# A change to a kernel

A Trainium2 kernel in raw Bass. Each change is traced through the code before it is run; then its result is given, and at the end why.

## The inputs

The reference program's inputs, by name, type and shape:

~~~text
L0_attn_x: float32 [4, 1024, 128]
L0_attn_W_in: float32 [128, 512]
L0_attn_conv_w: float32 [256, 4]
L0_attn_conv_b: float32 [256]
L0_attn_W_xproj: float32 [256, 40]
L0_attn_W_dt: float32 [8, 256]
L0_attn_b_dt: float32 [256]
L0_attn_A_log: float32 [256, 16]
L0_attn_D: float32 [256]
L0_attn_W_out: float32 [256, 128]
L0_ffn_wg: float32 [128, 8]
L0_ffn_w1: float32 [8, 128, 512]
L0_ffn_b1: float32 [8, 512]
L0_ffn_w2: float32 [8, 512, 128]
L0_ffn_b2: float32 [8, 128]
L1_attn_Wq: float32 [128, 128]
L1_attn_Wk: float32 [128, 128]
L1_attn_Wv: float32 [128, 128]
L1_attn_Wo: float32 [128, 128]
L1_attn_Wf1: float32 [128, 8]
L1_attn_Wf2: float32 [8, 128]
L1_attn_Wg1: float32 [128, 8]
L1_attn_Wg2: float32 [8, 128]
L1_attn_norm_weight: float32 [128]
L1_ffn_phi_w: float32 [2048, 128]
L1_ffn_phi_b: float32 [2048]
L1_ffn_expert_w: float32 [64, 128, 128]
L1_ffn_expert_b: float32 [64, 128]
~~~

## The kernel

This version passes the check below. Parts that the changes do not touch are left out, as marked.

~~~python
from contextlib import ExitStack
import numpy as np
import concourse.bass as bass
from concourse import mybir
F32 = mybir.dt.float32
BF16 = mybir.dt.bfloat16
U32 = mybir.dt.uint32
ALU = mybir.AluOpType
ACT = mybir.ActivationFunctionType
AX = mybir.AxisListType.X
P = 128
CHUNK = 512
EPS = 1e-5
LOWEST = -3.0e38
BATCH, TIME, D = 4, 1024, 128
TOKENS = BATCH * TIME
TILES = TOKENS // P
PER_BATCH = TIME // P
# ... lines 19 to 21 left out
E, K, H = 8, 2, 512
# ... lines 23 to 33 left out
NEXP, PSLOT = 64, 32
SOFT = NEXP * PSLOT
ST = SOFT // P
EPT = P // PSLOT
NH = NEXP // 2
UNITS = 2 * TILES
RING = 4
HW = SOFT // 2
# ... lines 42 to 50 left out
SP = 4
# ... lines 52 to 62 left out
def build(nc, a, out, disp, ytok, bvals, vrows, lrows):
    with ExitStack() as ctx:
        def sb(name, shape, dt=F32):
            return ctx.enter_context(nc.sbuf_tensor(name, shape, dt))
        sems = {}
        def sem(name):
            if name not in sems:
                sems[name] = ctx.enter_context(nc.semaphore(name))
            return sems[name]
# ... lines 72 to 77 left out
        X = sb("X", [P, TILES, D])
        XN = sb("XN", [P, TILES, ROW])
        XT = sb("XT", [P, BATCH, CONV_PAD + TIME])
        ps = ctx.enter_context(nc.psum_tensor("ps", [P, 8, CHUNK], F32))
        loads = [[], []]
        def resident(name, shape, src, dt=F32):
            t = sb("c_" + name, shape, dt)
            full = t[tuple(slice(None) for _ in shape)]
            loads[name not in ("ident", "rev", "wg", "row_id")].append((full, src))
            return t
        ident = resident("ident", [P, P], a["k_ident"])
# ... lines 89 to 92 left out
        b2 = resident("b2", [P, E, D], a["L0_ffn_b2"].partition_broadcast(P))
# ... lines 94 to 101 left out
        phiT = sb("c_phiT", [P, SOFT])
# ... lines 103 to 108 left out
        Wfg1 = resident("Wfg1", [P, P], a["h_Wfg1"])
        Wfg2 = resident("Wfg2", [P, 2, D], a["h_Wfg2"])
        norm_w = resident("norm_w", [P, 1], a["h_norm_w"])
# ... lines 112 to 117 stand in the diff
        eps = sb("eps", [P, 1])
        zero = sb("zero", [P, ROW])
        diag_D = sb("diag_D", [P, DT, P])
        W_bc3 = sb("W_bc3", [P, DT, LOW])
        one_row = sb("one_row", [P, LOW], BF16)
        A_neg = sb("A_neg", [P, DT, DS])
        stats = sb("stats", [P, TILES, 6])
        ln_s = sb("ln_s", [P, 9, TILES])
        stage = sb("stage", [P, HALVES, CHUNK])
        ARENA = 120 * 256
        arena = sb("arena", [P, ARENA])
        class Cut:
            def __init__(self):
                self.at = 0
            def __call__(self, shape, dt=F32):
                n = int(np.prod(shape))
# ... lines 134 to 146 left out
        cut = Cut()
        cut.at = ARENA - 6 * P
        setup_at = cut.at
        tri_f = cut([P])
# ... lines 151 to 156 stand in the diff
        dtile = cut([EC, PER_CHUNK, ROW])
        dT = stage
        hT = cut([EC, HB, CHUNK])
# ... lines 160 to 175 left out
        cut = Cut()
# ... lines 177 to 182 left out
        BCs = cut([TOKENS], BF16)
# ... lines 184 to 188 left out
        cut.at = 0
# ... lines 190 to 196 left out
        cut = Cut()
# ... lines 198 to 202 left out
        cut.at = NEXP * D + ST * D
# ... lines 204 to 216 left out
        vb.append(cut([TIME]))
# ... lines 218 to 220 left out
        cut = Cut()
        We = cut([NEXP, D])
        Lc = cut([RING, HW])
        mxC = [cut([TILES, PSLOT])]
        eb_at = cut.at
        eb = cut([ST, D])
        Ed = cut([RING, HW])
        Dd = cut([RING, HW])
# ... lines 229 to 233 left out
        mxC.append(cut([TILES, PSLOT]))
        cut.at = NEXP * D
        Yt = cut([ST, D])
        Lt = [cut([SOFT])]
        cut.at = eb_at
        Ec_last = cut([ST, P])
        Ec = [cut([ST, P]) for _ in range(RING - 1)] + [Ec_last]
        slotX = cut([SOFT])
# ... lines 242 to 247 stand in the diff
        part = [b2[:, j, :] for j in range(2)]
        lnz = b2[:, 2, :]
        Rz = [b2[:, 3 + j, :] for j in range(3)]
        def pbank(i, n=1):
            return ps[:, i, :] if n == 1 else ps[:, i:i + n, :].rearrange("p a b -> p (a b)")
# ... lines 253 to 259 left out
        def over(t, n):
            return t.unsqueeze(2).to_broadcast([t.shape[0], t.shape[1], n])
# ... lines 262 to 273 left out
        def stored_rows(s, u):
            return 16 * (2 + (UNITS // RING + 1) * s + u // RING + 1)
        def value_rows_stored(g):
            return 16 * (3 + (UNITS // RING if g < RING else 0))
        def loaded_rows(s, t):
            return 16 * (1 + SCANS // NB + (TILES + HD * BATCH) // NB * s + t // NB + 1)
# ... lines 280 to 312 left out
        def _(sp_):
            def tokens_in(b):
                sp_.dma_start(X[:, PER_BATCH * b:PER_BATCH * (b + 1), :],
                              a["L0_attn_x"][b].rearrange("(j p) d -> p j d", p=P)).then_inc(sem(f"row_in{b}"), 16)
            def clear_wide(t, name):
                n = 8 * t.shape[1]
                sp_.dma_start(t.rearrange("(p a c) d -> p a (c d)", p=P, c=8),
                              blank[:, 0:n].unsqueeze(1).to_broadcast([P, SLOTS // P // 8, n])).then_inc(sem(name), 16)
# ... lines 321 to 328 left out
            def clear(t, name):
                width = t.shape[1]
                sp_.dma_start(t.rearrange("(p a) d -> p a d", p=P),
                              zero[:, 0:width].unsqueeze(1).to_broadcast([P, SLOTS // P, width])).then_inc(sem(name), 16)
            for dst, src in loads[1]:
                sp_.dma_start(dst, src).then_inc(sem("consts1"), 16)
            def experts(m, k):
# ... lines 336 to 349 left out
                def rows(chunk, c, turned):
# ... lines 351 to 363 left out
                for c in range(EC):
                    rows(c, c, 0)
# ... lines 366 to 372 left out
                for g in range(TILES // GROUP):
                    sp_.dma_start(yg[:, GROUP * g:GROUP * (g + 1), :, :], yv[:, GROUP * g:GROUP * (g + 1), :, :])\
                        .then_inc(sem(f"got{g}"), 16)
# ... lines 376 to 386 left out
            for g in range(SCANS):
# ... lines 388 to 390 left out
                sp_.dma_start(Bs[:, g % NB, :], bvals[n, TIME * b:TIME * (b + 1)].partition_broadcast(P)).then_inc(sem(f"row_in{g % NB}"), 16)
            sp_.wait_ge(sem("scan_sum"), SCANS)
            sp_.dma_start(phiT[:, :], a["h_phi_wT"]).then_inc(sem("consts1"), 16)
            stage_end(sp_, 2)
            sp_.wait_ge(sem("phi_ps"), 4)
# ... lines 396 to 411 stand in the diff
                    if t >= len(Lt):
                        sp_.wait_ge(sem("LT"), 2 * (TILES * s + t - len(Lt) + 1))
                    elif q in (1, 2):
                        sp_.wait_ge(sem("xns"), TILES * s + TILES // 2 * q)
                    elif q == 3:
                        sp_.wait_ge(sem("Ed"), UNITS * (s + 1))
                        sp_.wait_ge(sem("Es"), UNITS * (s + 1))
                        sp_.wait_ge(sem("mD"), UNITS * (s + 1))
# ... lines 420 to 425 stand in the diff
                    half = slice(CHUNK * h, CHUNK * (h + 1))
                    sp_.wait_ge(sem("v_s"), 2 * b + h + 1)
                    sp_.dma_start(vrows[b][:, half], v_s[:, b % 2, half]).then_inc(sem(f"got{2 * b + h}"), 16)
                for h in range(HALVES):
                    sp_.wait_ge(sem(f"got{2 * b + h}"), value_rows_stored(2 * b + h))
                rows_by_v = vrows[b].rearrange("(h v) t -> v h t", v=HD)
                for v in range(HD):
# ... lines 433 to 435 left out
                    sp_.dma_start(vb[n % NB], rows_by_v[v].unsqueeze(1).to_broadcast([HEADS, HD, TIME]))\
                        .then_inc(sem(f"row_in{n % NB}"), 16)
# ... lines 438 to 453 left out
        def _(pool):
# ... lines 455 to 493 left out
            def step_size(v):
                b, h = v // 2, v % 2
                pool.wait_ge(sem("sp3"), v + 1)
                for d in range(DT):
                    part = slice(CHUNK * d, CHUNK * (d + 1))
                    pool.tensor_tensor(dlt[d][:, b * TIME + CHUNK * h:b * TIME + CHUNK * (h + 1)], sp_relu[:, v % SP, part],
                                       sp_ln[:, v % SP, part], ALU.add).then_inc(sem("delta"), 1)
            def input_term(g):
                b, d, n = unit(g)
                hold(pool, sem("dtu"), g // DS + 1)
                hold(pool, sem(f"row_in{g % NB}"), 16 * (g // NB + 2))
                if g >= NW:
                    hold(pool, sem("scan_sum"), g + 1 - NW)
                pool.tensor_tensor(w[g % NW], dtu[:, g // DS % 2, :], Bs[:, g % NB, :], ALU.mult).then_inc(sem("scan_in"), 1)
            def output_term(g):
                hold(pool, sem("scan"), g + 1)
                hold(pool, sem("Cs"), g // 2 + 1)
                pool.tensor_tensor(w[g % NW], w[g % NW], Cs[:, g // 2 % 2, :], ALU.mult).then_inc(sem("term_pool"), 1)
# ... lines 512 to 526 left out
            def soft(s, k, beside=None):
                base = UNITS * s
                def normalise(u, r):
                    hold(pool, sem("rD"), u + 1)
                    if not below(u, RING):
                        hold(pool, sem("slotX"), u + 1 - RING)
                    pool.tensor_tensor(Dd[:, r, :].rearrange("p (n q) -> p n q", q=PSLOT),
                                       Ed[:, r, :].rearrange("p (n q) -> p n q", q=PSLOT),
                                       over(rD[:, r, :], PSLOT), ALU.mult).then_inc(sem("Dd"), 1)
                def shift(u, r):
# ... lines 537 to 539 left out
                    pool.tensor_tensor(Ed[:, r, PSLOT * NA:].rearrange("p (n q) -> p n q", q=PSLOT),
                                       Lc[:, r, PSLOT * NA:].rearrange("p (n q) -> p n q", q=PSLOT),
                                       over(mD[:, r, NA:], PSLOT), ALU.add).then_inc(sem("Es"), 1)
# ... lines 543 to 546 left out
                        if beside and r == 1 and below(i, 1):
                            beside()
                        if not below(RING * i + r, 2):
                            normalise(u - 2, (r - 2) % RING)
# ... lines 551 to 562 stand in the diff
                pool.wait_ge(sem(f"row_in{n % NB}"), 16 * (SCANS // NB + 2 + (TILES + n) // NB))
                if v == 0:
                    pool.wait_ge(sem("kq"), 4 * b + 2)
                if n == IN_COMBINE:
# ... lines 567 to 569 left out
                pool.tensor_tensor(kv[n % NKV], k_s[:, b % 2, :], vb[n % NB], ALU.mult).then_inc(sem("scan_in"), 1)
            def query_term(n):
# ... lines 572 to 574 left out
                pool.tensor_tensor(kv[n % NKV], kv[n % NKV], q_s[:, n // HD % 2, :], ALU.mult).then_inc(sem("term_pool"), 1)
            def heads(y):
                for h in range(HALVES):
# ... lines 578 to 580 left out
                    pool.tensor_tensor(nrm[:, h, :], og[:, y % 2, CHUNK * h:CHUNK * (h + 1)], rms[:, h, :], ALU.mult)\
# ... lines 582 to 598 left out
        def _(act):
            chain = Chain(act, "act_chain")
# ... lines 601 to 617 left out
            def ln_copies(n, b, h, bank):
                c = 2 * b + h
                if n in KEPT:
                    hold(act, sem("ln_x"), 8 * n + c + 1)
                    act.activation(XN[:, ds(4 * c, 4), 0:D], stage[:, h, :].rearrange("p (j d) -> p j d", d=D),
                                   ACT.Copy).then_inc(sem("ln_keep"), 1)
                hold(act, sem("ln_T"), 8 * n + c + 1)
                rows = P - 1 if n == 3 else P
                act.activation(XT[0:rows, ds(b, 1), CONV_PAD + CHUNK * h:CONV_PAD + CHUNK * (h + 1)].rearrange("p a t -> p (a t)"),
                               pbank(bank)[0:rows, :], ACT.Copy).then_inc(sem("ln_XT"), 1)
# ... lines 628 to 640 left out
            def first_taps(v, h):
                for d in range(DT):
# ... lines 643 to 645 left out
                    act.activation(cacc[:, d, :], tap(d, h, 0), ACT.Copy, scale=conv_w[:, d, 0:1]).then_inc(sem(f"tap{d}"), 1)
            def experts(m, k):
# ... lines 648 to 654 left out
                if m == 0:
                    act.wait_ge(sem("consts1"), 16 * len(loads[1]))
# ... lines 657 to 663 left out
                def evac_T(v, c):
                    hold(act, sem("d_T"), v + 1)
                    act.activation(dT[:, c, :], pbank(c), ACT.Copy).then_inc(sem("dT"), 1)
# ... lines 667 to 716 left out
            def low_rank(v, b, h):
                hold(act, sem("bc_ps"), v + 1)
                act.activation(BCs[0:96, ds(b * TIME + CHUNK * h, CHUNK)], pbank(6 + h)[0:96, :], ACT.Copy).then_inc(sem("dts"), 1)
                if below(v, 1):
                    act.wait_ge(sem("ones"), 8)
                act.activation(dts[0:LOW - 96, ds(b, 1), CHUNK * h:CHUNK * (h + 1)].rearrange("p a t -> p (a t)"),
                               pbank(6 + h)[96:LOW, :], ACT.Copy).then_inc(sem("dts"), 1)
# ... lines 724 to 739 left out
            def output_gate(g):
# ... lines 741 to 745 left out
                act.activation(Cs[:, g // 2 % 2, :], pbank(0, 2), ACT.Copy).then_inc(sem("Cs"), 1)
# ... lines 747 to 763 left out
            def soft(s, k, beside=None, ahead=None):
                base = UNITS * s
                def copy_xt(t, r):
                    if not below(t, 2):
                        hold(act, sem("L"), base + 2 * t - 2)
                    act.activation(xts[:, r, :], XT[:, ds(t // PER_BATCH, 1), ds(CONV_PAD + (P * t) % TIME, P)]
                                   .rearrange("p a t -> p (a t)"), ACT.Copy).then_inc(sem("xts"), 1)
                def copy_xn(t, r):
                    if not below(t, 2):
                        hold(act, sem("slotX"), base + 2 * t - 2)
                    act.activation(xns[:, r, :], XN[:, ds(t, 1), 0:D].rearrange("p a d -> p (a d)"),
                                   ACT.Copy).then_inc(sem("xns"), 1)
                def copy_L(u, r):
                    hold(act, sem("L"), base + u + 1)
                    if not below(u, RING):
                        hold(act, sem("Es"), base + u + 1 - RING)
                        hold(act, sem("mD"), base + u + 1 - RING)
                        hold(act, sem(f"got{r}"), stored_rows(s, 0) - 16 + 16 // RING * (u - r))
                    act.activation(Lc[:, r, :], pbank(2 * (r % 2), 2), ACT.Copy).then_inc(sem("Lc"), 1)
                def units(i):
                    last = isinstance(i, int) and i == UNITS // RING - 1
                    for r in range(RING):
# ... lines 786 to 802 left out
                        act.activation(Ed[:, r, PSLOT * NA:], Ed[:, r, PSLOT * NA:], ACT.Exp).then_inc(sem("Ed"), 1)
# ... lines 804 to 818 left out
                def slots_root(h):
                    act.wait_ge(sem("slot_v"), 2 * s + h + 1)
                    chain(act.activation(slotB[:, 1024 * h:1024 * (h + 1)], pbank(4 + 2 * h, 2), ACT.Ln, bias=eps[:, :]))
# ... lines 822 to 830 left out
                def exp_T(t, p):
# ... lines 832 to 834 left out
                        act.wait_ge(sem("Yt"), 4 * (s + 1))
                    if p == 0 and t >= RING:
                        act.wait_ge(sem("Y"), v + 1 - RING)
                    act.activation(Ec[t % RING][:, 8 * p:8 * (p + 1), :].rearrange("p a b -> p (a b)"), pbank(2 * p, 2), ACT.Exp)\
                        .then_inc(sem("Ec"), 1)
                def inverse_sum(t):
                    v = first + t
                    act.wait_ge(sem("total"), v + 1)
                    act.activation(lnz, pbank(4)[:, 0:P], ACT.Ln).then_inc(sem("lnz"), 1)
                    act.wait_ge(sem("lnz"), v + 1)
# ... lines 845 to 850 stand in the diff
                exp_T(0, 1)
                slots_root(0)
                slots_root(1)
                exp_T(1, 0)
# ... lines 855 to 873 left out
                act.activation(Wo[:, :], Wo[:, :], ACT.Copy, scale=norm_w[:, 0:1]).then_inc(sem("Wo_w"), 1)
# ... lines 875 to 885 left out
            def value_rows(x):
                if x >= 2:
                    act.preload_act_table(ACT.Sigmoid)
                for h in range(HALVES):
                    act.wait_ge(sem("v_ps"), 2 * x + h + 1)
                    if x >= 2:
                        act.wait_ge(sem(f"got{2 * (x - 2) + h}"), value_rows_stored(2 * (x - 2) + h))
                    act.activation(v_s[:, x % 2, CHUNK * h:CHUNK * (h + 1)], gla_bank(x, "v", h), ACT.Copy).then_inc(sem("v_s"), 1)
            def low_rows(x):
                for h in range(HALVES):
                    act.wait_ge(sem("low_ps"), 2 * x + h + 1)
                    act.activation(low[:, h, :], gla_bank(x, "low", h), ACT.Copy).then_inc(sem("low"), 1)
# ... lines 898 to 918 left out
            def forget_bank(b):
# ... lines 920 to 924 left out
                act.activation(pbank(0, 2), f_s, ACT.Copy).then_inc(sem("f_bank"), 1)
            def query_bank(b):
# ... lines 927 to 929 left out
                act.activation(pbank(2, 2), q_s[:, b % 2, :], ACT.Copy).then_inc(sem("q_bank"), 1)
# ... lines 931 to 1017 left out
        def _(dve):
            chain = Chain(dve, "dve_chain")
# ... lines 1020 to 1031 left out
            def ln_shift(n, c):
                dve.wait_ge(sem("ln_rstd"), 8 * n + c + 1)
                dve.scalar_tensor_tensor(ln_s[:, 0, 4 * c:4 * (c + 1)], ln_s[:, 4, 4 * c:4 * (c + 1)], -1.0,
                                         ln_s[:, 7, 4 * c:4 * (c + 1)], ALU.mult, ALU.mult).then_inc(sem("ln_shift"), 1)
# ... lines 1036 to 1069 left out
            def locate(m, r, q=0):
# ... lines 1071 to 1091 left out
                dve.tensor_tensor(put_at[:, TILES * q + PER_CHUNK * c0:TILES * q + PER_CHUNK * c1], slot[:, q, ts], far[:, q, ts],
                                  ALU.add).then_inc(sem("slots"), 1)
            def number_rows():
                chain(dve.tensor_copy(XN[:, :, D], row_id[:, :]))
# ... lines 1096 to 1101 left out
            for c in range(CHUNKS):
                if c % 2 == 0:
                    dve.wait_ge(sem(f"row_in{c // 2}"), 16)
                ln_statistics(0, c)
                if c == 1:
                    dve.wait_ge(sem("consts0"), 16 * len(loads[0]))
                    chain(dve.tensor_scalar(tri[:, :], tri_f, -1.0, None, ALU.add))
# ... lines 1109 to 1118 left out
            def derive():
                dve.wait_ge(sem("consts1"), 16 * len(loads[1]))
                for d in range(DT):
                    dve.tensor_scalar(diag_D[:, d, :], ident[:, :], D_skip[:, d:d + 1], None, ALU.mult)
                dve.tensor_copy(W_bc3[:, :, 96:96 + RANK], W_x[:, :, 0:RANK])
                dve.memset(W_bc3[:, :, 96 + RANK:97 + RANK], 0.0)
                dve.tensor_copy(W_bc3[:, :, 97 + RANK:LOW], W_x[:, :, RANK:RANK + DS])
                chain(dve.memset(one_row[:, :], 0.0))
# ... lines 1127 to 1132 stand in the diff
                d21, e2, den, gt1, gt2 = g1[4], g1[5], g1[6], g1[7], g1[8]
                ok = g64[1].rearrange("p (a b) -> p a b", b=TILES)
                dve.tensor_tensor(d21, g1[1], g1[0], ALU.subtract).then_inc(sem("gates"), 1)
                chain(dve.tensor_scalar(ok, place, CAP + 0.5, None, ALU.is_lt))
                dve.wait_ge(sem("g_exp"), m + 1)
                chain(dve.tensor_scalar(den, e2, 1.0, None, ALU.add))
                chain(dve.reciprocal(gt1, den))
                chain(dve.tensor_tensor(gt2, e2, gt1, ALU.mult))
                for q, g in enumerate((gt1, gt2)):
                    chain(dve.scalar_tensor_tensor(gate[:, q, :], g, 0.5, ok[:, q, :], ALU.mult, ALU.mult))
# ... lines 1143 to 1145 left out
                for g in range(TILES // PUT):
                    dve.wait_ge(sem(f"put{g}"), 16 * PUT * (K * m + 1))
                    ids = XN[:, PUT * g:PUT * (g + 1), D]
                    dve.tensor_scalar(ids, ids, 1.0, None, ALU.add).then_inc(sem("second"), 1)
                sbase = 16 * m
                def places(v, r, loaded, used):
                    rows = dtile[:, r % 2, :, D]
# ... lines 1153 to 1155 left out
                    dve.tensor_scalar(empty[:, r, :], rows, 0.5, FAR, ALU.is_lt, ALU.mult).then_inc(sem("empty"), 1)
                    dve.wait_ge(sem("empty"), v + 1)
                    dve.scalar_tensor_tensor(y_at[:, PER_CHUNK * r:PER_CHUNK * (r + 1)], rows, -1.0, empty[:, r, :], ALU.add, ALU.add)\
                        .then_inc(sem("y_at"), 1)
                def add_bias(n, r, e):
                    dve.wait_ge(sem("l2"), done(m, n))
                    dve.tensor_tensor(yo[:, r, :, :], pbank(6 + r % 2).rearrange("p (j d) -> p j d", d=D),
                                      b2[:, ds(e, 1), :].to_broadcast([P, PER_CHUNK, D]), ALU.add).then_inc(sem("y_out"), 1)
# ... lines 1164 to 1168 left out
                def chunks(i, first, last=False):
                    for r in range(YR):
                        p, c = r // 2, r % 2
                        v = sbase + 4 * i + r
                        for hb in (1, 3):
                            dve.wait_ge(sem("l1"), HB * v + hb + 1)
                            dve.tensor_scalar(hT[:, c, hb, :], pbank(2 + hb),
                                              b1[:, ds(2 * i + p, 1), hb:hb + 1].rearrange("p a b -> p (a b)"), 0.0,
                                              ALU.add, ALU.max).then_inc(sem("hT_dve"), 1)
# ... lines 1178 to 1207 left out
            def split_bc(v, b, h):
# ... lines 1209 to 1212 left out
                dve.tensor_tensor(bcf[0:96, :], pbank(6 + h)[0:96, :], S[0:96, :], ALU.subtract).then_inc(sem("bc_rest"), 1)
# ... lines 1214 to 1217 left out
                dve.tensor_tensor(S[64:96, :], bcf[64:96, :], bcm[64:96, :], ALU.subtract).then_inc(sem("BCs"), 1)
            def project(b, first):
                for h in range(HALVES):
                    v = 2 * b + h
                    for j in range(1, DCONV):
                        for d in range(DT):
                            dve.wait_ge(sem(f"tap{d}"), 3 * v + j)
                            dve.scalar_tensor_tensor(cacc[:, d, :], tap(d, h, j), conv_w[:, d, j:j + 1], cacc[:, d, :],
                                                     ALU.mult, ALU.add).then_inc(sem(f"conv{d}" if j == DCONV - 1 else f"tap{d}"), 1)
# ... lines 1227 to 1229 left out
            def magnitude(v):
# ... lines 1231 to 1236 left out
                dve.scalar_tensor_tensor(sp_ln[:, v % SP, :], sp_relu[:, v % SP, :], -2.0, x, ALU.mult, ALU.add).then_inc(sem("sp1"), 1)
# ... lines 1238 to 1247 left out
            def spread_steps_times_u(q):
# ... lines 1249 to 1251 left out
                dve.tensor_tensor(dtu[:, q % 2, :], pbank(0, 2), uc[:, d, b, :], ALU.mult).then_inc(sem("dtu"), 1)
# ... lines 1253 to 1257 left out
            def output_term(g):
                dve.wait_ge(sem("scan"), g + 1)
                dve.wait_ge(sem("bc"), g + 2)
                dve.tensor_tensor(w[g % NW], w[g % NW], pbank(0, 2), ALU.mult).then_inc(sem("term_dve"), 1)
            def gated(q):
                b, d = q // DT, q % DT
                dve.wait_ge(sem("scan_sum"), DS * (q + 1))
                dve.tensor_tensor(uc[:, d, b, :], pbank(6, 2), zs[:, d, b, :], ALU.mult).then_inc(sem("yz"), 1)
# ... lines 1266 to 1299 left out
            def soft(s, k, beside=None):
                base = UNITS * s
                def maxima(u, t, r):
                    dve.wait_ge(sem("Lc"), u + 1)
                    if not below(u, RING):
                        dve.wait_ge(sem("Es"), u + 1 - RING)
                    dve.tensor_reduce(mD[:, r, :], Lc[:, r, :].rearrange("p (n q) -> p n q", q=PSLOT), AX, ALU.max, negate=True)\
                        .then_inc(sem("mD"), 1)
                    dve.tensor_reduce(mxC[r % 2][:, ds(t, 1), :].rearrange("p a q -> p (a q)"),
                                      pbank(2 * (r % 2), 2).rearrange("p (n q) -> p q n", q=PSLOT), AX, ALU.max)\
                        .then_inc(sem("mxC"), 1)
                def sums(u, r):
                    dve.wait_ge(sem("Ed"), u + 1)
                    dve.tensor_reduce(sD[:, r, NA:], Ed[:, r, PSLOT * NA:].rearrange("p (n q) -> p n q", q=PSLOT), AX, ALU.add)\
# ... lines 1314 to 1316 left out
                def units(i):
                    for r in range(RING):
                        u = base + RING * i + r
                        maxima(u, 2 * i + r // 2, r)
                        if not below(RING * i + r, 1):
                            sums(u - 1, (r - 1) % RING)
                        if beside and r == 1 and below(i, 1):
                            beside()
# ... lines 1325 to 1331 stand in the diff
                                      ALU.max, ALU.min).then_inc(sem("clipped"), 1)
                for h in range(2):
                    dve.wait_ge(sem("slot_m"), 2 * s + h + 1)
                    dve.tensor_tensor(slotA[:, 1024 * h:1024 * (h + 1)], slotX[:, 1024 * h:1024 * (h + 1)], pbank(4 + 2 * h, 2),
                                      ALU.subtract).then_inc(sem("slot_c"), 1)
                first = TILES * s
# ... lines 1338 to 1346 stand in the diff
                        .then_inc(sem("C"), 1)
                def residual(t0, t1):
                    dve.wait_ge(sem("Y"), first + t1)
                    xb = X[:, t0:t1, :]
                    at = t0 % PER_CHUNK
                    dve.scalar_tensor_tensor(xb, token_bank(s, t0)[:, P * at:P * (at + t1 - t0)].rearrange("p (j d) -> p j d", d=D), 0.5,
                                             xb, ALU.mult, ALU.add).then_inc(sem("s_add"), 1)
# ... lines 1354 to 1358 left out
                def slot_scale(h):
                    dve.wait_ge(sem("slot_r"), 2 * s + h + 1)
                    dve.tensor_tensor(slotA[:, 1024 * h:1024 * (h + 1)], slotA[:, 1024 * h:1024 * (h + 1)],
                                      slotB[:, 1024 * h:1024 * (h + 1)], ALU.mult).then_inc(sem("slot_n"), 1)
                tree(0)
                slot_scale(0)
                slot_scale(1)
                tree(1)
                weigh(0)
# ... lines 1368 to 1374 stand in the diff
                for t in range(FIRST, TILES):
                    weigh(t - 2)
                    c, step = (t - PER_CHUNK - LAG) // PER_CHUNK, (t - PER_CHUNK - LAG) % PER_CHUNK
# ... lines 1378 to 1381 left out
                    tree(t)
# ... lines 1383 to 1397 left out
            def silu_kq(x, j):
                t, c = ((k_s, 1.0), (q_s, float(HD) ** -0.5))[j]
                for h in range(HALVES):
                    dve.wait_ge(sem("kq_sig"), 4 * x + 2 * j + h + 1)
                    dve.scalar_tensor_tensor(t[:, x % 2, CHUNK * h:CHUNK * (h + 1)], gla_bank(x, "kq"[j], h), c, sg[:, h, :], ALU.mult, ALU.mult)\
# ... lines 1403 to 1410 left out
            def query_term(n):
                dve.wait_ge(sem("scan"), SCANS + n + 1)
                dve.wait_ge(sem("q_bank"), n // HD + 1)
                dve.tensor_tensor(kv[n % NKV], kv[n % NKV], pbank(2, 2), ALU.mult).then_inc(sem("term_dve"), 1)
            def gated(y):
                dve.wait_ge(sem("scan_sum"), SCANS + HD * (y + 1))
                dve.tensor_tensor(og[:, y % 2, :], g_s[:, y % 2, :], pbank(4, 2), ALU.mult).then_inc(sem("og"), 1)
            def attended(c):
                dve.wait_ge(sem("a_out"), c + 1)
                xb = X[:, 4 * c:4 * (c + 1), :]
                dve.tensor_tensor(xb, xb, pbank(6 + c % 2).rearrange("p (j d) -> p j d", d=D), ALU.add).then_inc(sem("a_add"), 1)
# ... lines 1422 to 1476 left out
        def _(pe):
            pe.wait_ge(sem("ones"), 7)
            pe.wait_ge(sem("consts0"), 16 * len(loads[0]))
# ... lines 1480 to 1534 left out
            def experts(m, k):
# ... lines 1536 to 1587 left out
                def weigh(g):
                    pe.wait_ge(sem(f"got{g}"), 16 * (m + 1))
# ... lines 1590 to 1675 left out
            def add(g):
# ... lines 1677 to 1729 left out
            pe.wait_ge(sem("consts1"), 16 * (len(loads[1]) + 1))
# ... lines 1731 to 1734 left out
            def soft(s, k, beside=None):
                base = UNITS * s
                pe.wait_ge(sem("consts1"), 16 * (len(loads[1]) + 2))
                pe.wait_ge(sem("x_one"), 16 * (s + 1))
                def logits(u, t, r):
# ... lines 1740 to 1742 left out
                    if not below(u, 2):
                        pe.wait_ge(sem("Lc"), u - 1)
                        pe.wait_ge(sem("mxC"), u - 1)
# ... lines 1746 to 1749 left out
                def gather(u, t, r, start, stop):
# ... lines 1751 to 1757 left out
                    ins.then_inc(sem("slotX"), 1)
# ... lines 1759 to 1770 left out
                for r in range(RING):
                    gather(base + UNITS - RING + r, TILES - 2 + r // 2, r, False, r >= 2)
                for h in range(2):
                    pe.wait_ge(sem("clipped"), 2 * s + h + 1)
                    for c in range(2):
                        at = 1024 * h + CHUNK * c
                        ins = pe.matmul(pbank(4 + 2 * h + c), mean_w[:, :], slotX[:, at:at + CHUNK], start=True, stop=True)
                    ins.then_inc(sem("slot_m"), 1)
                def slot_squares(h):
                    pe.wait_ge(sem("slot_sq"), 2 * s + h + 1)
                    for c in range(2):
                        at = 1024 * h + CHUNK * c
# ... lines 1783 to 1801 stand in the diff
                    pe.wait_ge(sem("tree"), v + 1)
                    if v:
                        pe.wait_ge(sem("Rz"), v)
                    if t == 0:
                        pe.wait_ge(sem("slot_r"), 2 * s + 1)
                    if t == 1:
                        pe.wait_ge(sem("Yt"), 4 * s + 1)
                    pe.matmul(pbank(4)[:, 0:P], same_p[:, :], part[t % 2], start=True, stop=True).then_inc(sem("total"), 1)
                def combine(t):
                    v, c, at = first + t, t // PER_CHUNK, t % PER_CHUNK
                    if t == 0:
                        pe.wait_ge(sem("Yt"), 4 * (s + 1))
# ... lines 1814 to 1817 left out
                    pe.wait_ge(sem("C"), v + 1)
                    for j in range(ST):
                        ins = pe.matmul(token_bank(s, t)[:, P * at:P * (at + 1)], Ec[t % RING][:, j, :], Yt[:, j, :],
                                        start=(j == 0), stop=(j == ST - 1))
# ... lines 1822 to 1828 stand in the diff
                        for t in range(4):
                            for j in range(EPT):
                                n = EPT * (4 * g + t) + j
                                ins = pe.matmul(pbank(4 + g)[PSLOT * j:PSLOT * (j + 1), P * t:P * (t + 1)],
# ... lines 1833 to 1838 stand in the diff
                turn_logits(1)
                total(0)
                slot_outputs()
                turn_logits(2)
# ... lines 1843 to 1867 left out
            def values(x, halves=range(HALVES)):
                for h in halves:
                    if x == 0:
                        pe.wait_ge(sem("Ec"), 2 * TILES - 1)
# ... lines 1872 to 1879 left out
            def low_rank(x):
                for h in range(HALVES):
                    if x:
                        pe.wait_ge(sem("v_s"), 2 * x + h + 1)
                    else:
                        pe.wait_ge(sem("Ec"), 2 * TILES)
# ... lines 1886 to 1999 left out
def constants():
    i = np.arange(P)
    f = np.float32
    hs = np.zeros((P, HD, P), f)
# ... lines 2004 to 2006 left out
    return {
        "k_ident": np.eye(P, dtype=f),
        "k_tri": (i[:, None] <= i[None, :]).astype(f),
# ... lines 2010 to 2015 stand in the diff
        "k_head_mean": (i[:, None] // HD == i[None, :] // HD).astype(f) / HD,
        "k_head_sum": hs,
    }
def kernel(**inputs):
    import concourse.bacc as bacc
    from concourse.bass_utils import run_bass_kernel_spmd
    arr = {k: np.ascontiguousarray(v) for k, v in inputs.items()}
    col = lambda v: np.ascontiguousarray(v.reshape(-1, P).T)
    arrays = {k: arr[k] for k in (
        "L0_attn_x", "L0_attn_W_in", "L0_attn_conv_w", "L0_attn_W_xproj", "L0_attn_A_log", "L0_attn_W_out", "L0_ffn_wg",
        "L0_ffn_w1", "L0_ffn_w2", "L0_ffn_b2", "L1_attn_Wq", "L1_attn_Wk", "L1_attn_Wv", "L1_attn_Wo", "L1_ffn_phi_b", "L1_ffn_expert_w", "L1_ffn_expert_b")}
    arrays["h_b1"] = np.ascontiguousarray(arr["L0_ffn_b1"].reshape(E, HB, P).transpose(2, 0, 1))
    arrays["h_Wfg1"] = np.zeros((P, P), arr["L1_attn_Wf1"].dtype)
    arrays["h_Wfg1"][:, :HD], arrays["h_Wfg1"][:, HD:2 * HD] = arr["L1_attn_Wf1"], arr["L1_attn_Wg1"]
    arrays["h_Wfg2"] = np.zeros((P, 2, D), arr["L1_attn_Wf2"].dtype)
    arrays["h_Wfg2"][:HD, 0], arrays["h_Wfg2"][HD:2 * HD, 1] = arr["L1_attn_Wf2"], arr["L1_attn_Wg2"]
    arrays["h_conv_b"] = col(arr["L0_attn_conv_b"])
    arrays["h_W_dt"] = np.zeros((P, DI), arr["L0_attn_W_dt"].dtype)
    arrays["h_W_dt"][:RANK], arrays["h_W_dt"][RANK] = arr["L0_attn_W_dt"], arr["L0_attn_b_dt"]
    arrays["h_D"] = col(arr["L0_attn_D"])
    arrays["h_phi_wT"] = np.ascontiguousarray(arr["L1_ffn_phi_w"].T)
# ... lines 2037 to 2045 left out
    ytok = [nc.dram_tensor(f"token_outputs{m}", (K * TOKENS, D), F32, kind="Internal").ap() for m in range(2)]
    bvals = nc.dram_tensor("input_gates", (DS, TOKENS), F32, kind="Internal").ap()
    vrows = nc.dram_tensor("value_rows", (BATCH, D, TIME), F32, kind="Internal").ap()
    lrows = nc.dram_tensor("logit_rows", (TOKENS, SOFT), F32, kind="Internal").ap()
# ... lines 2050 to 2052 left out
~~~

## The check

Each version is built for the chip and then run in the instruction-level simulator with its race detector on. The run must end, and the outputs must be finite and agree with the reference within bounds. A version can fail by a data race, a semaphore race, a deadlock, NaN or inf, wrong values, a read of memory that it has not written, or a refusal by the build. The simulator fills memory that was never written with NaN and refuses most reads of bytes that still belong to an earlier tile.

## Change 1, to the kernel above

~~~diff
--- before.py
+++ after.py
@@ -112,6 +112,8 @@
         head_mean = resident("head_mean", [P, P], a["k_head_mean"])
         tri = sb("tri", [P, P], BF16)
         row32 = sb("row32", [96, 32], BF16)
+        identb = sb("identb", [P, P], BF16)
+        half_rows_of = sb("half_rows_of", [P, 2, P], BF16)
         onesb = sb("onesb", [P, P], BF16)
         mean_w = sb("mean_w", [P, P])
         segs = sb("segs", [P, 44 * E])
@@ -151,6 +153,8 @@
         row32_f = cut([32])[0:96, :]
         loads[0].append((tri_f, a["k_tri"]))
         loads[1].append((row32_f, a["k_row32"]))
+        halves_f = cut([2, PSLOT])
+        loads[1].append((halves_f, a["k_row_halves"]))
         cut = Cut()
         w1s = cut([2, H])
         w2s = cut([2, HB, D])
@@ -242,6 +246,9 @@
         slotA = cut([SOFT])
         slotB = cut([SOFT])
         Lt.append(cut([SOFT]))
+        mCT = cut([TOKENS // 2], BF16)
+        mCs = b2[:, :, :].rearrange("p a b -> p (a b)").bitcast(BF16).rearrange("p (t h q) -> p t h q", h=2, q=2 * PSLOT)
+        sums8 = slotX[:, 0:8 * P].rearrange("p (a b) -> p a b", b=P)
         XN_flat = XN[:, :, :].rearrange("p a b -> p (a b)")
         half_rows = TILES // 2 * ROW
         Lt = [Lt[1], XN_flat[:, 0:SOFT], XN_flat[:, half_rows:half_rows + SOFT], Lt[0]]
@@ -396,16 +403,15 @@
             sp_.dma_start(phiT[P - 1:P, :], a["L1_ffn_phi_b"].rearrange("(a e) -> a e", a=1)).then_inc(sem("consts1"), 16)
             experts(1, 2)
             def soft(s):
-                sp_.dma_start(We, a["L1_ffn_expert_w"].rearrange("n d h -> d n h")).then_inc(sem("we"), 16)
                 ebs = a["L1_ffn_expert_b"].rearrange("(s j) h -> j s h", j=EPT)
-                for j in range(EPT):
-                    sp_.dma_start(eb[PSLOT * j:PSLOT * (j + 1), :, :], ebs[j].partition_broadcast(PSLOT))\
-                        .then_inc(sem("we"), 16)
-                for u in range(UNITS):
-                    sp_.wait_ge(sem("Lc"), UNITS * s + u + 1)
-                    sp_.dma_start(lrows[P * (u // 2):P * (u // 2 + 1), HW * (u % 2):HW * (u % 2 + 1)], Lc[:, u % RING, :])\
-                        .then_inc(sem(f"got{u % RING}"), 16)
-                for t in range(TILES):
+                def expert_weights(i):
+                    if i < ST:
+                        sp_.dma_start(We[:, EPT * i:EPT * (i + 1), :],
+                                      a["L1_ffn_expert_w"][EPT * i:EPT * (i + 1), :, :].rearrange("n d h -> d n h")).then_inc(sem("we"), 16)
+                    elif i < ST + EPT:
+                        j = i - ST
+                        sp_.dma_start(eb[PSLOT * j:PSLOT * (j + 1), :, :], ebs[j].partition_broadcast(PSLOT)).then_inc(sem("we"), 16)
+                def load_rows(t):
                     q = t % len(Lt)
                     for u in (2 * t, 2 * t + 1):
                         sp_.wait_ge(sem(f"got{u % RING}"), stored_rows(s, u))
@@ -420,6 +426,17 @@
                         for r in range(RING):
                             sp_.wait_ge(sem(f"got{r}"), stored_rows(s, UNITS - 1))
                     sp_.dma_start(Lt[q], lrows[P * t:P * (t + 1), :]).then_inc(sem(f"row_in{q}"), 16)
+                for u in range(UNITS):
+                    sp_.wait_ge(sem("Lc"), UNITS * s + u + 1)
+                    sp_.dma_start(lrows[P * (u // 2):P * (u // 2 + 1), HW * (u % 2):HW * (u % 2 + 1)], Lc[:, u % RING, :])\
+                        .then_inc(sem(f"got{u % RING}"), 16)
+                    if u % 3 == 2:
+                        expert_weights(u // 3)
+                    if u == UNITS // 2 + PER_BATCH:
+                        load_rows(0)
+                        load_rows(1)
+                for t in range(2, TILES):
+                    load_rows(t)
             soft(0)
             for b in range(BATCH):
                 for h in range(HALVES):
@@ -551,12 +568,6 @@
                 dispatch_loop(pool, units)
                 for r in (2, 3):
                     normalise(base + UNITS - RING + r, r)
-                pool.wait_ge(sem("mx"), s + 1)
-                for t in range(TILES):
-                    rows = Lt[t % len(Lt)].rearrange("p (n q) -> p n q", q=PSLOT)
-                    pool.wait_ge(sem(f"row_in{t % len(Lt)}"), loaded_rows(s, t))
-                    pool.tensor_tensor(rows, rows, mxC[0][:, t, :].unsqueeze(1).to_broadcast([P, NEXP, PSLOT]), ALU.subtract)\
-                        .then_inc(sem("Lm"), 1)
             soft(0, 3)
             def product(n):
                 b, v = n // HD, n % HD
@@ -845,6 +856,11 @@
                     if t >= len(Rz):
                         act.wait_ge(sem("C"), v + 1 - len(Rz))
                     act.activation(Rz[t % len(Rz)], lnz, ACT.Exp, scale=-1.0).then_inc(sem("Rz"), 1)
+                def copy_maxima(g):
+                    act.wait_ge(sem("mCT_ps"), 2 * s + g + 1)
+                    act.activation(mCT[:, 1024 * g:1024 * (g + 1)], pbank(2 + g).bitcast(BF16), ACT.Copy).then_inc(sem("mCT"), 1)
+                copy_maxima(0)
+                copy_maxima(1)
                 slot_square(0)
                 exp_T(0, 0)
                 slot_square(1)
@@ -1127,6 +1143,10 @@
                 dve.memset(one_row[:, 96 + RANK:97 + RANK], 1.0 / P)
                 for j in range(3):
                     dve.tensor_copy(W_bc3[:, :, 32 * j:32 * (j + 1)], W_x[:, :, RANK:RANK + 32])
+                for h in range(2):
+                    dve.tensor_copy(half_rows_of[:, h, :].rearrange("p (j q) -> p j q", q=PSLOT),
+                                    halves_f[:, h, :].unsqueeze(1).to_broadcast([P, EPT, PSLOT]))
+                dve.tensor_copy(identb[:, :], ident[:, :])
                 chain(dve.tensor_copy(row32[:, :], row32_f))
             dve.wait_ge(sem("ones"), 4)
             def experts(m, k):
@@ -1325,7 +1345,12 @@
                 dispatch_loop(dve, units)
                 sums(base + UNITS - 1, RING - 1)
                 dve.wait_ge(sem("mxC"), UNITS * (s + 1))
-                dve.tensor_tensor(mxC[0], mxC[0], mxC[1], ALU.max).then_inc(sem("mx"), 1)
+                chain(dve.tensor_tensor(mxC[0], mxC[0], mxC[1], ALU.max))
+                by_half = mxC[0].rearrange("p (h t) q -> p t h q", h=2)
+                chain(dve.tensor_scalar(mCs[:, :, :, 0:PSLOT], by_half, -1.0, None, ALU.mult))
+                for h in range(2):
+                    dve.scalar_tensor_tensor(mCs[:, :, h, PSLOT:2 * PSLOT], by_half[:, :, h, :], -1.0, mCs[:, :, h, 0:PSLOT],
+                                             ALU.mult, ALU.subtract).then_inc(sem("mCs"), 1)
                 dve.wait_ge(sem("slotX"), UNITS * (s + 1))
                 for h in range(2):
                     dve.tensor_scalar(slotX[:, HW * h:HW * (h + 1)], pbank(4 + 2 * h, 2), -33000.0, 65000.0,
@@ -1338,9 +1363,15 @@
                 def tree(t):
                     v = first + t
                     dve.wait_ge(sem("Ec"), 2 * (v + 1))
+                    if v:
+                        dve.wait_ge(sem("tree"), v)
+                    E = Ec[t % RING]
+                    chain(dve.tensor_tensor(sums8, E[:, 0:8, :], E[:, 8:16, :], ALU.add))
+                    chain(dve.tensor_tensor(sums8[:, 0:4, :], sums8[:, 0:4, :], sums8[:, 4:8, :], ALU.add))
+                    chain(dve.tensor_tensor(sums8[:, 0:2, :], sums8[:, 0:2, :], sums8[:, 2:4, :], ALU.add))
                     if t >= 2:
                         dve.wait_ge(sem("total"), v - 1)
-                    dve.tensor_reduce(part[t % 2], Ec[t % RING].rearrange("p a b -> p b a"), AX, ALU.add).then_inc(sem("tree"), 1)
+                    dve.tensor_tensor(part[t % 2], sums8[:, 0, :], sums8[:, 1, :], ALU.add).then_inc(sem("tree"), 1)
                 def weigh(t):
                     dve.wait_ge(sem("Rz"), first + t + 1)
                     dve.tensor_tensor(Ec[t % RING], Ec[t % RING], Rz[t % len(Rz)].unsqueeze(1).to_broadcast([P, ST, P]), ALU.mult)\
@@ -1368,7 +1399,9 @@
                 for g in range(4):
                     dve.wait_ge(sem("Yt_ps"), 4 * s + g + 1)
                     if g == 0:
-                        dve.wait_ge(sem("we"), 16 * (1 + EPT) * (s + 1))
+                        dve.wait_ge(sem("we"), 16 * (ST + EPT) * (s + 1))
+                        for r in range(RING):
+                            dve.wait_ge(sem(f"got{r}"), stored_rows(s, UNITS - 1))
                     dve.tensor_tensor(Yt[:, 4 * g:4 * (g + 1), :], pbank(4 + g).rearrange("p (s h) -> p s h", h=D),
                                       eb[:, 4 * g:4 * (g + 1), :], ALU.add).then_inc(sem("Yt"), 1)
                 tree(2)
@@ -1783,19 +1816,32 @@
                         ins = pe.matmul(pbank(4 + 2 * h + c), mean_w[:, :], slotB[:, at:at + CHUNK], start=True, stop=True)
                     ins.then_inc(sem("slot_v"), 1)
                 first = TILES * s
+                def turn_maxima():
+                    pe.wait_ge(sem("mCs"), 2 * (s + 1))
+                    pe.wait_ge(sem("Lc"), UNITS * (s + 1))
+                    for g in range(2):
+                        for j in range(8):
+                            ins = pe.transpose(pbank(2 + g).bitcast(BF16)[:, P * j:P * (j + 1)],
+                                               mCs[:, 8 * g + j, :, :].rearrange("p h q -> p (h q)"), identb[:, :])
+                        ins.then_inc(sem("mCT_ps"), 1)
                 def turn_logits(t):
                     v = first + t
-                    pe.wait_ge(sem("Lm"), v + 1)
+                    h, at_m = t // (TILES // 2), P * (t % (TILES // 2))
                     if t == 0:
-                        pe.wait_ge(sem("Lc"), UNITS * (s + 1))
-                        pe.wait_ge(sem("mxC"), UNITS * (s + 1))
+                        pe.wait_ge(sem("mCT"), 2 * (s + 1))
+                    maxima = mCT[:, at_m:at_m + P].unsqueeze(1).to_broadcast([P, 4, P])
                     for p in range(2):
                         if t:
                             pe.wait_ge(sem("Ec"), 2 * v + p - 1)
+                        for k in range(2):
+                            pe.matmul(pbank(2 * p + k), half_rows_of[:, h, :], maxima, start=True, stop=False)
+                        if p == 0:
+                            pe.wait_ge(sem(f"row_in{t % len(Lt)}"), loaded_rows(s, t))
                         for j in range(8):
                             at = 8 * p + j
-                            ins = pe.transpose(pbank(2 * p + j // 4)[:, P * (j % 4):P * (j % 4 + 1)],
-                                               Lt[t % len(Lt)][:, P * at:P * (at + 1)], ident[:, :])
+                            ins = pe.matmul(pbank(2 * p + j // 4)[:, P * (j % 4):P * (j % 4 + 1)],
+                                            Lt[t % len(Lt)][:, P * at:P * (at + 1)], ident[:, :],
+                                            start=False, stop=(j % 4 == 3), is_transpose=True)
                         ins.then_inc(sem("LT"), 1)
                 def total(t):
                     v = first + t
@@ -1822,7 +1868,7 @@
                     ins.then_inc(sem("Y"), 1)
                 def slot_outputs():
                     pe.wait_ge(sem("slot_r"), 2 * (s + 1))
-                    pe.wait_ge(sem("we"), 16 * (1 + EPT) * (s + 1))
+                    pe.wait_ge(sem("we"), 16 * (ST + EPT) * (s + 1))
                     pe.wait_ge(sem("lnz"), first + 1)
                     for g in range(4):
                         pe.wait_ge(sem("slot_t"), 2 * s + g // 2 + 1)
@@ -1833,6 +1879,7 @@
                                                 slotA[:, PSLOT * n:PSLOT * (n + 1)], We[:, n, :], start=True, stop=True,
                                                 skip_group_check=True)
                         ins.then_inc(sem("Yt_ps"), 1)
+                turn_maxima()
                 turn_logits(0)
                 slot_squares(0)
                 slot_squares(1)
@@ -2010,6 +2057,8 @@
         "k_row_id": (K * np.arange(TOKENS).reshape(P, TILES) + 1).astype(f),
         "k_rev": np.broadcast_to(np.arange(E, 0, -1).astype(f), (P, E)).copy(),
         "k_row32": (np.arange(96)[:, None] % 32 == np.arange(32)[None, :]).astype(f),
+        "k_row_halves": ((i[:, None, None] // 64 == np.arange(2)[None, :, None])
+                         & (i[:, None, None] % PSLOT == np.arange(PSLOT)[None, None, :])).astype(f),
         "k_center": (np.eye(P) - (i[:, None] == P - 1)).astype(f),
         "k_ones": np.ones((1, BATCH, TIME), f),
         "k_same_p": (i[:, None] % PSLOT == i[None, :] % PSLOT).astype(f),
~~~

### Trace

1. Hunks in order.
 - Two new bf16 SBUF tensors, `identb` (256 B) and `half_rows_of` (512 B).
 - Constant `halves_f`, cut in the setup region and appended to `loads[1]`.
 - `mCT` cut in the arena; `mCs` laid over `b2`; `sums8` laid over `slotX`.
 - SP: `We` and `eb` loads in 20 pieces on `we`; `load_rows(0)` and `load_rows(1)` at u == 40.
 - Pool: the `Lm` loop goes, with its waits on `mx` and `row_in`.
 - ACT: `copy_maxima` reads banks 2 and 3 into `mCT`.
 - DVE: derive copies; `mCs` in place of `mx`; `tree` as four adds; new `got` waits before `Yt`.
 - PE: `turn_maxima`; `turn_logits` seeds the bank by matmul and adds fp32 transposes; `we` counts.
 - Constant `k_row_halves`.

2. Setup cut. `cut.at` = 30720 - 768 = 29952; `tri_f` takes 128 floats, `row32_f` 32, `halves_f` 64, ending at 30176. The constant's shape (128, 2, 32) matches. `loads[1]` grows by one before its DMAs are issued, and the printed `consts1` waits use `len(loads[1])`. `derive` waits for the full count before reading `halves_f`. This closes.

3. Arena end, in floats. `We` 8192, `Lc` 4096, `mxC[0]` 1024 give `eb_at` = 13312. Four `Ec` tiles of 2048 end at 21504, `slotX` 23552, `slotA` 25600, `slotB` 27648, the appended `Lt` 29696, `mCT` 2048 bf16 = 1024 floats: 30720 = ARENA exactly. It fits with nothing spare. The other SBUF growth is 768 B per partition; the full total cannot be formed from the printed lines.

4. Layout of `mCs`. `b2` is 8 × 128 fp32 = 2048 bf16 = 16 × 2 × 64. `by_half` maps tile t = 16h + tt. Columns 0:32 hold bf16(-max), columns 32:64 hold -max minus that. Transpose of index 8g + j lands in bank 2 + g at bf16 column 128j (1024 bf16 = 2 KiB, one bank), then in `mCT` at 128(8g + j). `turn_logits(17)` uses h = 1, at_m = 128, index 1: correct. Row k of `mCT` is 64h + 32·part + q; `half_rows_of` picks k // 64 == h and k % 32 == m % 32, so both parts are summed. Two bf16 parts leave a small residue, and the same shift applies to numerator and sum for one q, so it cancels.

5. Does `mCs` collide with `part`, `lnz`, `Rz` or the expert bias? The bias reads in `add_bias` are earlier on DVE, with the drain of DVE's `stage_end` between them and the first `mCs` write. `tree(0)` writes `part[0]` after `Ec`, which follows `LT`, which follows `mCT`, which follows the `mCT_ps` transposes. `lnz` and `Rz` follow `total`. All are ordered. The first `mCs` write is chained before its readers, and the two increments match `2 * (s + 1)`.

6. Banks 0 to 3. The old t == 0 waits on `Lc` and `mxC` are gone from `turn_logits`. `turn_maxima` waits `mCs`, issued after DVE waited `mxC` = 64, and `Lc` = 64. ACT reads bank 2 after its first eight transposes while PE writes bank 3, a different bank. `turn_logits(0)` waits for both `mCT` increments before writing. For t = 1, p = 0 the wait is `Ec` >= 1, for p = 1 `Ec` >= 2, both ahead of the seeding matmuls. No collision.

7. Accumulation. Each bank gets one start=True matmul over 512 columns, then four fp32 transposes with start=False over disjoint 128-column quarters. The Trainium skill's PSUM page says transposes of 1- or 2-byte elements never accumulate; these are fp32, which that sentence does not cover, and it states that an fp32 transpose sets the bits. The bf16 transposes in `turn_maxima` each clear the bank's bits, but nothing accumulates there. Output dtype of the bf16 transposes equals the input's. Whether fp32 transposes add, the Trainium skill does not say outright; its general flag rule (bit set, so add) gives the sum. It remains a residual risk.

8. Weights. u % 3 == 2 gives u = 2, 5, …, 62, so i = 0..20; i = 0..15 load `We[4i:4i+4]`, 16..19 load `eb`, 20 does nothing. Twenty DMAs add 320, and both printed waits ask 16 · 20 = 320. `eb` at 13312..15360 is overwritten by `Ec_last` only after `Yt` = 4.

9. Early loads and a hang. At u = 40, `load_rows(0)` needs `got0`, `got1` >= 48, met by stores 0 and 1. Its target 27648..29696 had no dispatch wait before either. `load_rows(1)` waits `xns` >= 16. Could ACT be blocked? `copy_L(u)` needs the store of u - 4; stores through 40 are issued, so ACT may run to u = 44. `copy_xn(15)` needs `slotX` >= 28, whose units end long before 40. The exact place of `copy_xn` is left out, but the slack is over ten units. The target is the first 2048 floats of XN, inside tiles 0..15, already copied.

10. `Yt` over `Lc`. The removed Pool path carried store completion through `row_in`. DVE now waits `got0..3` at `stored_rows(0, 63)` = 16 · 18 = 288; the next increments reach 304, matching `value_rows_stored`. Closed. `Ec` over `Ed` and `Dd`: `LT` follows the gathers in PE order, and these follow `Dd`, thus Pool's and DVE's reads.

11. `tree`. Each add is chained, the last waits `total`, and the next tree waits `tree` >= v before overwriting `sums8`. `slotX` was last read by `slot_c` on DVE and by PE before `slot_m`. Could a next-stage buffer overlay `sums8` while `tree(31)` runs? That stage's cuts are left out; `product` waits `kq`, from DVE. Nothing printed shows a conflict. `mCT`'s last read precedes PE's `values` in PE order.

12. Pool's removed block. Next is `product`, behind `row_in` counts that SP reaches only after every row load. The new load counts per `row_in{q}` are unchanged, and no printed wait names `Lm` or `mx`. PE now waits `row_in` itself before reading `Lt`.

13. Weighing: counts, layouts and orders close on the printed lines. The riskiest new access is the fp32 transpose added onto the seeded bank, closed by start=True on the seed and start=False after it. Lesser risks are the unseen overlay of `sums8` and the arena filled to its last byte. The forecast is a pass.

Verdict before the run: it passes the check (chance of passing: 69 in 100).

### Result

The version passed the check. It also gave the right result on a Trainium2 chip.

## Why change 1 passed

A near version failed with a data race:

~~~text
RaceCondition: Single-core race (core 0)
WRITE(arena) without proper synchronization with prior op READ(arena) that updates got0 to 288, but this WRITE only waited on got0 >= 272. The prior op is SDMA packets on HWDGE queue of SP (qSPDynamicHW) engines 0,1,2,3,4,5,6,7,8,9,10,11,12,13,14,15 (#336 on engine 0).
Prior Instruction I-752 :  SP DMACopy wait:S[Lc]>=61 out=[dt.float32@logit_rows_set+7864320:[[2048, 128], [1, 1024]]] in=[dt.float32@arena_set+8192:[[30720, 128], [1, 1024]]] queue=qSPDynamicHW mode=Copy oob_is_err=True cce_op=AluOpType.bypass single_packet=False ant_dge_precooked=True  update:S[got0]+=16
[cut]
~~~

From that version to this one:

~~~diff
--- before.py
+++ after.py
@@ -1401,4 +1401,6 @@
                     if g == 0:
                         dve.wait_ge(sem("we"), 16 * (ST + EPT) * (s + 1))
+                        for r in range(RING):
+                            dve.wait_ge(sem(f"got{r}"), stored_rows(s, UNITS - 1))
                     dve.tensor_tensor(Yt[:, 4 * g:4 * (g + 1), :], pbank(4 + g).rearrange("p (s h) -> p s h", h=D),
                                       eb[:, 4 * g:4 * (g + 1), :], ALU.add).then_inc(sem("Yt"), 1)
~~~

The likeliest place to break was the `Yt` write. `Yt` starts at `NEXP * D` = 8192 and spans 2048 floats, so it overlays `Lc` slots 0 and 1, which SP's stores to `lrows` read.

The message names such a store: `in=arena_set+8192`, waiting `Lc` >= 61. That is u = 60, slot 0, which raises `got0` to 288. The write waited only for 272, the value `copy_L(60)` requires: 48 - 16 + 4·60. The cut message does not name the writer; it is likely the `Yt` add, because only the `got` loop before it differs. That loop waits for `stored_rows(s, UNITS - 1)` = 16·18 = 288.

Before the change every row load was issued after all the stores. The `row_in0` count that Pool awaited therefore came from a DMA behind store 60 on the same queue; that this was the protection is an inference. The skill's DMA page says a later descriptor's completion guarantees that earlier ones on that engine's queue have finished reading.

Now `load_rows(0)` and `load_rows(1)` go out at u = 40, and the last counted `we` load after u = 59. Only tiles 0 and 1 are needed before `Yt`, so nothing awaited lies behind store 60. The deciding rule comes from the message: the write must be ordered after the store's completion. The near version on a chip: not run.

The trace in hindsight. Step 10 decided it, with the right line and 288. Its cause is incomplete: "The removed Pool path carried store completion" leaves out that PE still awaits `row_in`; by the inference above, moving loads 0 and 1 ahead of the later stores is what broke the link. Step 13 ranked the transpose riskiest instead.

Step 11, "Each add is chained", is false: three of the four adds are chained, and the last increments `tree`.

The pass does not settle step 7's doubt, and neither does the chip run: by step 4 the shift cancels, so right outputs do not by themselves show that the fp32 transposes added to the seed. The pass settles the unseen overlay of `sums8` for the check. Step 9's place of `copy_xn`, step 8's condition before `Ec_last` and step 11's next-stage cuts rested on left-out lines.

To carry over. When a change issues some loads earlier on a DMA queue, list which later writes relied on those loads' completion to prove that earlier-queued stores had read their source, and check that each overlaid buffer still has a wait for the last store's full count, or for that of a DMA behind that store on the same queue and engines.
